# A change to a kernel

A Trainium2 kernel in raw Bass. Each change is traced through the code before it is run; then its result is given, and at the end why.

## The inputs

From the reference program:

~~~python
kernel_name = 'mk_conv_preact_d2_conv_nchw384_r4_25cd39'
_drawn_inputs = setup_inputs
def setup_inputs(seed: int=0):
    np.random.seed(seed)
    _w = jnp.asarray
    def _rec_inputs():
        import jax
        import jax.numpy as jnp
        _gk = jax.random.key(seed)
        x = -0.0002221 + 1 * jax.random.normal(jax.random.fold_in(_gk, 1), (16, 96, 16, 16), jnp.float32)
        return x
    x = _rec_inputs()
    def _L0_conv_setup():
        import jax, jax.numpy as jnp
        import numpy as np
        from jax import lax
        NUM_HEADS = 8
        EPS = 1e-12
        def _l2norm(t):
            n = jnp.sqrt(jnp.sum(t * t, axis=-1, keepdims=True))
            return t / jnp.maximum(n, EPS)
        key = jax.random.key(seed)
        k1, k2, k3, k4 = jax.random.split(key, 4)
        b, c, h, w = (16, 96, 16, 16)
        x = jax.random.normal(k1, (b, c, h, w), dtype=jnp.float32)
        w_qkv = jax.random.normal(k2, (3 * c, c), dtype=jnp.float32) * (1.0 / np.sqrt(c))
        w_dw = jax.random.normal(k3, (3 * c, 1, 3, 3), dtype=jnp.float32) * (1.0 / 3.0)
        w_proj = jax.random.normal(k4, (c, c), dtype=jnp.float32) * (1.0 / np.sqrt(c))
        temperature = jnp.ones((1, NUM_HEADS, 1, 1), dtype=jnp.float32)
        return {'x': x, 'w_qkv': w_qkv, 'w_dw': w_dw, 'w_proj': w_proj, 'temperature': temperature}
    _L0_conv_all = _L0_conv_setup()
    _L0_conv_in = {k: v for k, v in _L0_conv_all.items() if k in ('w_qkv', 'w_dw', 'w_proj', 'temperature')}
    del _L0_conv_all
    def _L1_conv_setup():
        import jax, jax.numpy as jnp
        import numpy as np
        B, C, H, W = (32, 96, 28, 28)
        E, HID, K = (4, 96, 2)
        key = jax.random.key(seed)
        ks = jax.random.split(key, 5)
        x = jax.random.normal(ks[0], (B, C, H, W), jnp.float32)
        gate_w = jax.random.normal(ks[1], (C, E), jnp.float32) * 0.02
        gate_b = jnp.zeros((E,), jnp.float32)
        w1 = jax.random.normal(ks[2], (E, HID, C), jnp.float32) * 0.02
        b1 = jnp.zeros((E, HID), jnp.float32)
        w2 = jax.random.normal(ks[3], (E, C, HID), jnp.float32) * 0.02
        b2 = jnp.zeros((E, C), jnp.float32)
        return {'x': x, 'gate_w': gate_w, 'gate_b': gate_b, 'w1': w1, 'b1': b1, 'w2': w2, 'b2': b2}
    _L1_conv_all = _L1_conv_setup()
    _L1_conv_in = {k: v for k, v in _L1_conv_all.items() if k in ('gate_w', 'gate_b', 'w1', 'b1', 'w2', 'b2')}
    del _L1_conv_all
    return {'x': x, 'L0_conv_w_qkv': _L0_conv_in['w_qkv'], 'L0_conv_w_dw': _L0_conv_in['w_dw'], 'L0_conv_w_proj': _L0_conv_in['w_proj'], 'L0_conv_temperature': _L0_conv_in['temperature'], 'L1_conv_gate_w': _L1_conv_in['gate_w'], 'L1_conv_gate_b': _L1_conv_in['gate_b'], 'L1_conv_w1': _L1_conv_in['w1'], 'L1_conv_b1': _L1_conv_in['b1'], 'L1_conv_w2': _L1_conv_in['w2'], 'L1_conv_b2': _L1_conv_in['b2']}
def setup_inputs(seed=0):
    import zlib
    import numpy as np
    out = dict(_drawn_inputs(seed))
    spreads = {'L0_conv_temperature': (1.0, 0.6),
     'L1_conv_gate_b': (0.0, 0.8),
     'L1_conv_b1': (0.0, 0.335),
     'L1_conv_b2': (0.0, 0.1)}
    factors = {'L1_conv_gate_w': 8.0}
    for name, (base, spread) in spreads.items():
        noise = np.random.default_rng([zlib.crc32(name.encode()), seed]).standard_normal(out[name].shape)
        drawn = base * np.exp(spread * noise) if base else spread * noise
        out[name] = jnp.asarray(drawn.astype(out[name].dtype))
    for name, factor in factors.items():
        out[name] = (out[name] * factor).astype(out[name].dtype)
    return out
~~~

## The kernel

This version passes the check below. Parts that the changes do not touch are left out, as marked.

~~~python
from contextlib import ExitStack
import concourse.bass as bass
from concourse import mybir
ALU = mybir.AluOpType
ACT = mybir.ActivationFunctionType
AX = mybir.AxisListType
F32 = mybir.dt.float32
F16 = mybir.dt.float16
BF16 = mybir.dt.bfloat16
B, C, H, W = 16, 96, 16, 16
HW = H * W
PAIRS = B // 2
T = 2 * HW
TILES = T // 128
TAPS = 9
HEADS = 8
D = C // HEADS
GROUP = C // 32
EXPERTS = 4
ED = EXPERTS * C
MT = ED // 128
QK = 2 * C
GN_EPS = 1e-5
L2_EPS = 1e-12
X_SCALE = 16.0
W_SCALE = 16.0
TINY = 1e-20
URANK = 6
U = 2 * URANK
VP = W + 2
VLEN = H * VP
PACKS = 6
NT = PAIRS * TILES
EARLY = 4 * TILES
HT = PAIRS * MT
CHAIN_COLS = [(0, 2), (2, 6), (6, 10), (10, 16), (16, 20), (20, 24), (24, 28), (28, 30), (30, 32)]
TURN_CHAIN = {0: 1, 1: 2, 3: 3, 4: 4, 6: 5}
X_CHAIN = [0, 1, 1, 2, 2, 3, 3, 3]
Y_CHAIN = [4, 4, 5, 5, 6, 6, 7, 8]
STATS_BEFORE = [1, 3, 5, 9, 10, 12, 14, 15, 16]
RELU_DVE = (2, 14, 17)
CONSTS = [("ident", 128), ("avg", C), ("dev", C), ("head", C), ("slot", D), ("tri", 16),
          ("sel", 2), ("part", 3)]
CONST_AT = {}
# ... lines 45 to 48 left out
CONST_W = _at
def build(nc, x, w_qkv, w_dw, w_proj, temperature, gate_w, gate_b, w1, b1, w2, b2, consts, out):
    ctx = ExitStack()
    with ctx:
        def sb(name, shape, dt=F32):
            return ctx.enter_context(nc.sbuf_tensor(name, shape, dt))
        def sem(name):
            return ctx.enter_context(nc.semaphore(name))
        cst = sb("cst", [128, CONST_W])
        def const(name, parts):
            a, b = CONST_AT[name]
            return cst[0:parts, a:b]
# ... lines 61 to 102 left out
        mv = sb("mv", [C, 32, 2])
        dev2 = sb("dev2", [C, 32])
        var_dev = sb("var_dev", [C, 32])
        var_eps = sb("var_eps", [C, 32])
        rstd = sb("rstd", [C, 32])
        shift = sb("shift", [C, 32])
# ... lines 109 to 146 left out
        beaten = sb("beaten", [128, NT, 16])
        rank = sb("rank", [128, NT, EXPERTS])
        chosen = sb("chosen", [128, 2, NT, EXPERTS])
        present = sb("present", [128, 3, 2, EXPERTS])
        top_all = sb("top_all", [128, 2, NT, EXPERTS])
        top = sb("top", [128, 2, NT])
        top_diff = sb("top_diff", [128, NT])
        top_exp = sb("top_exp", [128, NT])
# ... lines 155 to 180 left out
        def ps(name, width=512):
            return ctx.enter_context(nc.psum_tensor(name, [128, width], F32))
        qk_ps = [ps("qk_ps0"), ps("qk_ps1")]
        v_ps = ps("v_ps", 1024)
        sc_ps = ps("sc_ps")
        small_ps = ps("small_ps")
# ... lines 187 to 190 left out
        coef_ps = hid_ps[0:3]
        y_ps = [mix_ps[:, :], v_bank[1]]
        uT_bank = [sc_ps, out_ps, sc_ps, out_ps]
        MEAN, DEVI, VAR = 0, 32, 64
        SQ, RK = QK, QK + 4
        COUNT, BIAS = 0, 64
        def logit_ps(p):
# ... lines 198 to 223 left out
        dev_ready = sem("dev_ready")
# ... lines 225 to 227 left out
        rstd_ready = sem("rstd_ready")
        norm_done = sem("norm_done")
# ... lines 230 to 250 left out
        rk_taken = sem("rk_taken")
# ... lines 252 to 264 left out
        logit_free = sem("logit_free")
# ... lines 266 to 273 left out
        top_exp_ready = sem("top_exp_ready")
        present_ready = sem("present_ready")
# ... lines 276 to 282 left out
        u_ready = sem("u_ready")
        uT_done = sem("uT_done")
        u_taken = sem("u_taken")
# ... lines 286 to 291 left out
        out_dram = out.rearrange("(i b) c h w -> i c b (h w)", b=2)
        def wait(eng, s, value):
            if value > 0:
                eng.wait_ge(s, value)
        def chunk(c):
            return slice(0, EARLY) if c == 0 else slice(EARLY, NT)
        def pair_packed(i):
            return 16 * PACKS * (i // 2 if i % 2 == 0 else (i + 1) // 2)
        def inner(t, dx):
            return t[0:C, dx, :, 1:H + 1, :]
# ... lines 302 to 307 left out
        def by_dve(h):
            return sum(1 for n in RELU_DVE if n <= h)
# ... lines 310 to 314 left out
        def gate_beaten(eng, c):
            t = chunk(c)
            eng.wait_ge(compared, 3 * c + 1)
            eng.tensor_tensor(tied[:, t, :], ties[:, t, :],
                              const("tri", 128).unsqueeze(1).broadcast_to([128, t.stop - t.start, 16]), ALU.mult)\
               .then_inc(compared, 1)
            eng.wait_ge(compared, 3 * c + 2)
            eng.tensor_tensor(beaten[:, t, :], tied[:, t, :],
                              beats[:, t, :, :].rearrange("p t e j -> p t (e j)"), ALU.add).then_inc(compared, 1)
# ... lines 324 to 375 left out
        def _(eng):
# ... lines 377 to 395 left out
            def take_qk(i, b):
                eng.wait_ge(tile_done, TILES * i + 2 * b + 2)
                wait(eng, gram_done, i)
                src = qk_ps[b][:, 0:2 * QK].rearrange("p (t o) -> p t o", t=2)
                eng.copy(qk_sb[:, 2 * b:2 * b + 2, :], src)
                eng.activation(qk_sq[:, 2 * b:2 * b + 2, :], src, ACT.Square).then_inc(qk_taken, 1)
            def square_dev(k):
                lo, hi = CHAIN_COLS[k]
                eng.wait_ge(mean_ready, k + 1)
                eng.activation(dev2[:, lo:hi], small_ps[0:C, DEVI + lo:DEVI + hi], ACT.Square).then_inc(dev_ready, 1)
            def normalise(i):
                p = i % 2
                eng.wait_ge(norm_done, X_CHAIN[i] + 1)
                wait(eng, lo_mid, i - 1)
                for b in range(2):
                    a = eng.activation(xs[p][:, b * HW:(b + 1) * HW], x_sb[:, i, b * HW:(b + 1) * HW], ACT.Identity,
# ... lines 412 to 430 left out
            def heads_exp(a):
                eng.wait_ge(max_ready, a + 1)
                for b in range(2):
                    e = eng.activation(sc_exp[:, b, :], sc_qk[:, b, :], ACT.Exp, bias=neg_max[:, b:b + 1],
                                       accum_out=sc_sum[:, b:b + 1])
                e.then_inc(exp_ready, 1)
            def take_mix(a):
                eng.wait_ge(mix_done, a + 1)
                wait(eng, out_done, a)
                eng.copy(mix_sb[:, :, :], mix_ps[0:C, 0:QK].rearrange("p (b o) -> p b o", b=2)).then_inc(mix_ready, 1)
            def normalise2(i):
                at = 16 + 2 * i
                eng.wait_ge(norm_done, Y_CHAIN[i] + 1)
                wait(eng, gate_done, i - 3)
                wait(eng, xn2_lo_ready, i - 3)
                for b in range(2):
                    a = eng.activation(xn2[i % 4][:, b * HW:(b + 1) * HW], x_sb[:, i, b * HW:(b + 1) * HW],
                                       ACT.Identity, scale=rstd[:, at + b:at + b + 1], bias=shift[:, at + b:at + b + 1])
                a.then_inc(xn2_ready, 1)
                eng.wait_ge(xn2_ready, i + 1)
                eng.copy(xn2_hi[:, i, :], xn2[i % 4][:, :]).then_inc(xn2_hi_ready, 1)
            def relu(h):
                m, n = h // MT, h % MT
                eng.wait_ge(hid_done, h + 1)
                eng.activation(hidden[:, m, n, :], hid_ps[h % 4], ACT.Relu, bias=b1_scaled[:, n:n + 1])\
                   .then_inc(hid_by_act, 1)
            def gate_exps(c):
                eng.wait_ge(g_in_ready, c + 1)
                eng.activation(g_exp[:, chunk(c), :], g_in[:, chunk(c), :], ACT.Exp).then_inc(g_exp_ready, 1)
            def top_exps(c):
                eng.wait_ge(top_diff_ready, c + 1)
                eng.activation(top_exp[:, chunk(c)], top_diff[:, chunk(c)], ACT.Exp).then_inc(top_exp_ready, 1)
            def take_u(n):
                eng.wait_ge(uT_done, n + 1)
                eng.copy(u_sb[:, n * 1024:(n + 1) * 1024],
                         uT_bank[n][0:U, :].bitcast(BF16)[:, 0:1024]).then_inc(u_taken, 1)
            square_dev(0)
            normalise(0)
# ... lines 469 to 473 left out
            for i in range(PAIRS):
# ... lines 475 to 488 left out
                take_qk(i, 0)
                if i >= 5:
                    normalise2(i - 5)
                if i == 0:
                    copy_late()
                if i == PAIRS - 1:
                    normalise2(3)
                if i >= 1:
                    heads_exp(i - 1)
            take_qk(7, 1)
            take_mix(6)
            relu(0)
            square_dev(6)
            relu(1)
            relu(3)
            normalise2(4)
            heads_exp(7)
            square_dev(7)
            relu(4)
            take_mix(7)
            relu(5)
            relu(6)
            gate_exps(0)
            relu(7)
            normalise2(5)
            square_dev(8)
            relu(8)
            normalise2(6)
            relu(9)
            relu(10)
            relu(11)
            normalise2(7)
            top_exps(0)
            relu(12)
            relu(13)
            gate_exps(1)
            relu(15)
            relu(16)
            take_u(0)
            for h in range(18, HT):
                relu(h)
            eng.wait_ge(bias_done, 1)
            eng.copy(bias32[:, :], small_ps[0:U, BIAS:BIAS + C]).then_inc(bias_copied, 1)
            take_u(1)
            top_exps(1)
            take_u(2)
            take_u(3)
        @block.gpsimd
        def _(eng):
# ... lines 538 to 552 left out
            def low_xn2(i):
                eng.wait_ge(xn2_hi_ready, i + 1)
                eng.tensor_tensor(xn2_lo[:, i, :], xn2[i % 4][:, :], xn2_hi[:, i, :], ALU.subtract)\
                   .then_inc(xn2_lo_ready, 1)
            def sum_squares(a):
                sq = qk_sq[:, :, :].rearrange("p (b h) o -> p b h o", b=2)
                eng.wait_ge(qk_taken, 2 * a + 2)
                eng.tensor_tensor(sq_sum[:, :, :], sq[:, :, 0, :], sq[:, :, 1, :], ALU.add).then_inc(sq_ready, 1)
            def head_rnorm(a):
                eng.wait_ge(norm2_ready, a + 1)
                eng.tensor_tensor(rnorm[:, :], norm2[:, :], minus_half[:, 0:4], ALU.pow).then_inc(rnorm_ready, 1)
            def root(k):
                lo, hi = CHAIN_COLS[k]
                eng.wait_ge(eps_ready, k + 1)
                eng.tensor_tensor(rstd[:, lo:hi], var_eps[:, lo:hi], minus_half[:, 0:hi - lo], ALU.pow)\
                   .then_inc(rstd_ready, 1)
# ... lines 569 to 579 left out
                    root(TURN_CHAIN[i])
                if i >= 5:
                    low_xn2(i - 5)
            sum_squares(7)
            head_rnorm(7)
            root(6)
            low_xn2(3)
            root(7)
            low_xn2(4)
            gate_beaten(eng, 0)
            root(8)
            low_xn2(5)
            low_xn2(6)
            low_xn2(7)
            steps = [0]
            def step(ins):
                steps[0] += 1
                ins.then_inc(bias_step, 1)
                eng.wait_ge(bias_step, steps[0])
# ... lines 599 to 611 left out
        def _(eng):
# ... lines 613 to 626 left out
            def conv_taps(i, n, first, last):
# ... lines 628 to 659 left out
                if last == TAPS:
                    mm.then_inc(tile_done, 1)
            def keep_warm(n, to=qk_ps[1]):
                for _ in range(n):
                    eng.matmul(to[:, 0:128], ones[:, :], ones[:, :], start=True, stop=True)
            def norm_means(k, gates):
                lo, hi = CHAIN_COLS[k]
                eng.wait_ge(mv_ready, k + 1)
                wait(eng, norm_done, k)
                wait(eng, logit_free, gates)
                if k == 0:
                    eng.wait_ge(in_c, 16)
                eng.matmul(small_ps[0:C, MEAN + lo:MEAN + hi], const("avg", C), mv[:, lo:hi, 0], start=True, stop=True)
                eng.matmul(small_ps[0:C, DEVI + lo:DEVI + hi], const("dev", C), mv[:, lo:hi, 0], start=True, stop=True)\
                   .then_inc(mean_ready, 1)
            def norm_vars(k):
                lo, hi = CHAIN_COLS[k]
                eng.wait_ge(vd_ready, k + 1)
                eng.matmul(small_ps[0:C, VAR + lo:VAR + hi], const("avg", C), var_dev[:, lo:hi], start=True, stop=True)\
                   .then_inc(var_ready, 1)
            def project_v(i):
                p = i % 2
                eng.wait_ge(hi_mid, i + 1)
                eng.wait_ge(lo_mid, i + 1)
                wait(eng, tap_done, 8 * i)
                if i == 0:
                    eng.wait_ge(wv_set, 2)
                    eng.wait_ge(v_zero, 1)
                for b in range(2):
                    to = v_bank[b][0:C, VP:VP + VLEN].rearrange("c (h w) -> c h w", w=VP)[:, :, 2:VP]
                    for n, (wt, xt) in enumerate(((wv_hi, x_a), (wv_lo, x_a), (wv_hi, x_lo))):
                        mm = eng.matmul(to, wt[:, :], inner(xt[p], 1)[:, b], start=(n == 0), stop=(n == 2))
                mm.then_inc(v_ready, 1)
            def gram(a):
                eng.wait_ge(qk_taken, 2 * a + 2)
                wait(eng, rk_taken, a)
                for b in range(2):
                    for h in range(2):
                        eng.matmul(sc_ps[0:C, b * C:(b + 1) * C], qk_sb[:, 2 * b + h, 0:C],
                                   qk_sb[:, 2 * b + h, C:QK], start=(h == 0), stop=(h == 1))
            def norms(a):
                eng.wait_ge(sq_ready, a + 1)
                if a == 0:
                    eng.wait_ge(ones_set, 2)
                for b in range(2):
                    for kind in range(2):
                        at = SQ + 2 * kind + b
                        mm = eng.matmul(sc_ps[0:C, at:at + 1], sq_sum[:, b, kind * C:(kind + 1) * C],
                                        ones[:, 0:1], start=True, stop=True)
                mm.then_inc(gram_done, 1)
            def spread_rk(a):
                eng.wait_ge(diag_ready, a + 1)
                eng.matmul(sc_ps[0:C, RK:RK + 2 * D], const("head", C), k_diag[:, :, :].rearrange("p b e -> p (b e)"),
                           start=True, stop=True).then_inc(rk_done, 1)
            def mix_heads(a):
                eng.wait_ge(attn_ready, a + 1)
                if a == 0:
                    eng.wait_ge(late_set, 2)
                    eng.wait_ge(w1_lo_set, 1)
                for b in range(2):
                    mm = eng.matmul(mix_ps[0:C, b * C:(b + 1) * C], attn[:, b, :], wprojT[:, :], start=True, stop=True)
                mm.then_inc(mix_done, 1)
            def apply_mix(a):
                eng.wait_ge(mix_ready, a + 1)
                eng.wait_ge(tap_done, 8 * (a + 1))
                wait(eng, x1_done, a)
                for b in range(2):
                    mm = eng.matmul(out_ps[0:C, b * HW:(b + 1) * HW], mix_sb[:, b, :],
                                    v_acc[a % 3][:, b, :].rearrange("c (h w) -> c h w", w=VP)[:, :, 0:W],
                                    start=True, stop=True)
                mm.then_inc(out_done, 1)
            def gate(p, chains, mixes):
                eng.wait_ge(xn2_ready, p + 1)
                wait(eng, logit_free, p)
                if p < 3:
                    eng.wait_ge(norm_done, chains)
                else:
                    eng.wait_ge(mix_ready, mixes)
                for t in range(TILES):
                    mm = eng.matmul(logit_ps(p)[:, 4 * t:4 * t + 4], xn2[p % 4][:, t * 128:(t + 1) * 128],
                                    gate_w_sb[:, :], start=True, stop=True)
                mm.then_inc(gate_done, 1)
            def first(h):
                m, n = h // MT, h % MT
                if h >= 4:
                    wait_hidden_taken(eng, h - 4)
                elif h < 2:
                    eng.wait_ge(qk_taken, 2 * PAIRS - 1 + h)
                else:
                    eng.wait_ge(tap_done, 8 * PAIRS)
                if n == 0:
                    eng.wait_ge(xn2_lo_ready, m + 1)
                to = hid_ps[h % 4]
                eng.matmul(to, w1_hi[:, n, :], xn2_hi[:, m, :], start=True, stop=False)
                eng.matmul(to, w1_lo[:, n, :], xn2_hi[:, m, :], start=False, stop=False)
                eng.matmul(to, w1_hi[:, n, :], xn2_lo[:, m, :], start=False, stop=True).then_inc(hid_done, 1)
# ... lines 756 to 762 left out
            for i in range(PAIRS):
# ... lines 764 to 786 left out
                if i == 0:
                    prepare_late()
                if i >= 5:
                    gate(i - 5, {5: 5, 6: 6, 7: 6}[i], 0)
                if i + 1 < PAIRS:
                    project_v(i + 1)
            first(0)
            mix_heads(6)
            gram(7)
            norm_means(6, 3)
            first(1)
            norms(7)
            apply_mix(6)
            norm_vars(6)
            first(2)
            first(3)
            spread_rk(7)
            first(4)
            norm_means(7, 3)
            first(5)
            mix_heads(7)
            norm_vars(7)
            first(6)
            apply_mix(7)
            gate(3, 0, 8)
            first(7)
            gate(4, 0, 8)
            first(8)
            norm_means(8, 3)
            gate(5, 0, 8)
            first(9)
            norm_vars(8)
            first(10)
            gate(6, 0, 8)
            first(11)
            first(12)
            first(13)
            gate(7, 0, 8)
            first(14)
            def turn_u(n):
                for s in range(8):
                    mm = eng.transpose(uT_bank[n][0:U, :].bitcast(BF16)[:, s * 128:(s + 1) * 128],
                                       u_tok[:, 8 * n + s, :], ident_bf[:, :])
                mm.then_inc(uT_done, 1)
            eng.wait_ge(u_ready, 1)
            eng.wait_ge(rk_taken, PAIRS)
            eng.wait_ge(x1_done, PAIRS)
            turn_u(0)
            turn_u(1)
            for h in (15, 16, 17, 18):
                first(h)
            eng.wait_ge(present_ready, 1)
            eng.wait_ge(norm_done, 9)
            both = present[:, 2, :, :]
            eng.matmul(small_ps[0:U, COUNT:COUNT + 2 * EXPERTS], ones[:, 0:U], both.rearrange("p r e -> p (r e)"),
                       start=True, stop=True)
            for r in range(2):
# ... lines 844 to 886 left out
            eng.wait_ge(spread_ready, 1)
            eng.wait_ge(u_taken, 1)
            for m in range(MT):
                coef(0, m)
            keep_warm(3, mix_ps[:, 256:512])
            eng.wait_ge(u_taken, 2)
            second(0)
            second(1)
            eng.wait_ge(u_ready, 2)
            turn_u(2)
            turn_u(3)
            second(2)
            eng.wait_ge(u_taken, 4)
            for i in range(3, PAIRS - 1):
                second(i)
            last_second(PAIRS - 1)
        @block.vector
        def _(eng):
# ... lines 905 to 990 left out
            def x_stats(i):
                eng.wait_ge(in_x[i], 16)
                image_stats(i, 2 * i)
            def x1_stats(i):
                eng.wait_ge(x1_done, i + 1)
                image_stats(i, 16 + 2 * i)
            def channel_means(k):
                eng.wait_ge(stats_done, STATS_BEFORE[k])
                for at in range(*CHAIN_COLS[k]):
                    s = eng.bn_aggr(mv[:, at, :], stats[:, at, :])
                s.then_inc(mv_ready, 1)
            def add_dev(k):
                lo, hi = CHAIN_COLS[k]
                eng.wait_ge(mv_ready, k + 1)
                eng.wait_ge(dev_ready, k + 1)
                eng.tensor_tensor(var_dev[:, lo:hi], mv[:, lo:hi, 1], dev2[:, lo:hi], ALU.add).then_inc(vd_ready, 1)
            def add_eps(k):
                lo, hi = CHAIN_COLS[k]
                eng.wait_ge(var_ready, k + 1)
                eng.tensor_scalar(var_eps[:, lo:hi], small_ps[0:C, VAR + lo:VAR + hi], GN_EPS, X_SCALE ** -2,
                                  ALU.add, ALU.mult).then_inc(eps_ready, 1)
            def make_shift(k):
                lo, hi = CHAIN_COLS[k]
                eng.wait_ge(rstd_ready, k + 1)
                eng.scalar_tensor_tensor(out=shift[:, lo:hi], in0=small_ps[0:C, MEAN + lo:MEAN + hi], scalar=-1.0,
                                         in1=rstd[:, lo:hi], op0=ALU.mult, op1=ALU.mult).then_inc(norm_done, 1)
            OUTER = [(dy, dx) for dy in (-1, 0, 1) for dx in (-1, 0, 1) if (dy, dx) != (0, 0)]
            def taps(i, lo, hi):
                if lo == 0:
                    eng.wait_ge(v_init, i + 1)
# ... lines 1021 to 1026 left out
            def add_mix(a):
                eng.wait_ge(out_done, a + 1)
                eng.tensor_tensor(x_sb[:, a, :], x_sb[:, a, :], out_ps[0:C, :], ALU.add).then_inc(x1_done, 1)
# ... lines 1030 to 1040 left out
            def head_factors(a):
                eng.wait_ge(rnorm_ready, a + 1)
                eng.tensor_tensor(k_diag[:, :, :], const("slot", C).unsqueeze(1).broadcast_to([C, 2, D]),
                                  rnorm[:, 2:4].unsqueeze(2).broadcast_to([C, 2, D]), ALU.mult)\
                   .then_inc(diag_ready, 1)
                eng.tensor_scalar(q_fac[:, :], rnorm[:, 0:2], temp_sb[:, 0:1], None, ALU.mult).then_inc(qfac_set, 1)
            def head_max(a):
                eng.wait_ge(rk_done, a + 1)
                eng.wait_ge(picked_set, a + 1)
                eng.tensor_tensor(sc_k[:, :, :], picked[:, :, :],
                                  sc_ps[0:C, RK:RK + 2 * D].rearrange("p (b e) -> p b e", b=2), ALU.mult)\
                   .then_inc(rk_taken, 1)
                eng.wait_ge(rk_taken, a + 1)
                eng.wait_ge(qfac_set, a + 1)
                wait(eng, exp_ready, a)
                eng.tensor_tensor(sc_qk[:, :, :], sc_k[:, :, :], q_fac[:, :].unsqueeze(2).broadcast_to([C, 2, D]),
                                  ALU.mult).then_inc(score_set, 1)
                eng.wait_ge(score_set, a + 1)
                eng.tensor_reduce(neg_max[:, :], sc_qk[:, :, :], AX.X, ALU.max, negate=True).then_inc(max_ready, 1)
            def head_attn(a):
                eng.wait_ge(exp_ready, a + 1)
                eng.reciprocal(sc_rec[:, :], sc_sum[:, :]).then_inc(rec_set, 1)
                eng.wait_ge(rec_set, a + 1)
                wait(eng, mix_done, a)
                for b in range(2):
                    s = eng.scalar_tensor_tensor(out=attn[:, b, :].rearrange("p (h e) -> p h e", h=HEADS),
                                                 in0=sc_exp[:, b, :].unsqueeze(1).broadcast_to([C, HEADS, D]),
                                                 scalar=sc_rec[:, b:b + 1],
                                                 in1=const("head", C).rearrange("p (h e) -> p h e", h=HEADS),
                                                 op0=ALU.mult, op1=ALU.mult)
                s.then_inc(attn_ready, 1)
            def take_logits(p):
                eng.wait_ge(gate_done, p + 1)
                eng.scalar_tensor_tensor(
                    out=logits[:, p, :, :], in0=logit_ps(p).rearrange("p (t e) -> p t e", t=TILES),
                    scalar=1.0 / X_SCALE, in1=gate_b_sb[:, :].unsqueeze(1).broadcast_to([128, TILES, EXPERTS]),
                    op0=ALU.mult, op1=ALU.add).then_inc(logit_free, 1)
            def relu(h):
                m, n = h // MT, h % MT
                eng.wait_ge(hid_done, h + 1)
                eng.tensor_scalar(hidden[:, m, n, :], hid_ps[h % 4], b1_scaled[:, n:n + 1], 0.0, ALU.add, ALU.max)\
                   .then_inc(hid_by_dve, 1)
            steps = [0]
            def step(ins):
                steps[0] += 1
                ins.then_inc(g_step, 1)
                eng.wait_ge(g_step, steps[0])
            def gate_logits(c):
                t = chunk(c)
                flat = logits[:, :, :, :].rearrange("p i t e -> p (i t) e")[:, t, :]
                eng.wait_ge(logit_free, EARLY // TILES if c == 0 else PAIRS)
                step(eng.tensor_reduce(g_max[:, t], flat, AX.X, ALU.max))
                eng.tensor_tensor(g_in[:, t, :], flat, g_max[:, t].unsqueeze(2).broadcast_to(list(flat.shape)),
                                  ALU.subtract).then_inc(g_in_ready, 1)
            def gate_compare(c):
                t = chunk(c)
                every = [128, t.stop - t.start, EXPERTS, EXPERTS]
                score_j = g_exp[:, t, :].unsqueeze(2).broadcast_to(every)
                score_e = g_exp[:, t, :].unsqueeze(3).broadcast_to(every)
                eng.wait_ge(g_exp_ready, c + 1)
                eng.tensor_tensor(beats[:, t, :, :], score_j, score_e, ALU.is_gt)
                eng.tensor_tensor(ties[:, t, :].rearrange("p t (e j) -> p t e j", e=EXPERTS), score_j, score_e,
                                  ALU.is_equal).then_inc(compared, 1)
            def gate_rank(c):
                t = chunk(c)
                eng.wait_ge(compared, 3 * c + 3)
                step(eng.tensor_reduce(rank[:, t, :], beaten[:, t, :].rearrange("p t (e j) -> p t e j", e=EXPERTS),
                                       AX.X, ALU.add))
            def gate_present(c):
                t = chunk(c)
                eng.tensor_scalar(chosen[:, 0, t, :], rank[:, t, :], 0.0, None, ALU.is_equal)
                step(eng.tensor_scalar(chosen[:, 1, t, :], rank[:, t, :], 1.0, None, ALU.is_equal))
                step(eng.tensor_reduce(present[:, c, :, :], chosen[:, :, t, :].rearrange("p r t e -> p r e t"),
                                       AX.X, ALU.max))
                if c == 1:
                    eng.tensor_tensor(present[:, 2, :, :], present[:, 0, :, :], present[:, 1, :, :], ALU.max)\
                       .then_inc(present_ready, 1)
            def gate_scores(c):
                t = chunk(c)
                n = t.stop - t.start
                step(eng.tensor_reduce(g_sum[:, t], g_exp[:, t, :], AX.X, ALU.add))
                step(eng.reciprocal(g_rec[:, t], g_sum[:, t]))
                step(eng.tensor_tensor(g_prob[:, t, :], g_exp[:, t, :],
                                       g_rec[:, t].unsqueeze(2).broadcast_to([128, n, EXPERTS]), ALU.mult))
                step(eng.tensor_tensor(top_all[:, :, t, :], chosen[:, :, t, :],
                                       g_prob[:, t, :].unsqueeze(1).broadcast_to([128, 2, n, EXPERTS]), ALU.mult))
                step(eng.tensor_reduce(top[:, :, t], top_all[:, :, t, :], AX.X, ALU.add))
                eng.tensor_tensor(top_diff[:, t], top[:, 1, t], top[:, 0, t], ALU.subtract).then_inc(top_diff_ready, 1)
            def gate_weights(c):
                t = chunk(c)
                eng.wait_ge(top_exp_ready, c + 1)
                step(eng.tensor_scalar(top_den[:, t], top_exp[:, t], 1.0, None, ALU.add))
                step(eng.reciprocal(top_w[:, 0, t], top_den[:, t]))
                step(eng.tensor_tensor(top_w[:, 1, t], top_exp[:, t], top_w[:, 0, t], ALU.mult))
            def gate_parts(c):
                t = chunk(c)
                n = t.stop - t.start
                step(eng.tensor_copy(tw_hi[:, :, t], top_w[:, :, t]))
                step(eng.tensor_tensor(tw_rest[:, :, t], top_w[:, :, t], tw_hi[:, :, t], ALU.subtract))
                step(eng.tensor_copy(tw_mid[:, :, t], tw_rest[:, :, t]))
                step(eng.tensor_tensor(tw_lo[:, :, t], tw_rest[:, :, t], tw_mid[:, :, t], ALU.subtract))
                for part, at, k in ((tw_hi, 0, 3), (tw_mid, 3, 2), (tw_lo, 5, 1)):
                    s = eng.tensor_copy(
                        u_tok[:, t, :].rearrange("p t (r u) -> p r t u", r=2)[:, :, :, at:at + k],
                        part[:, :, t].unsqueeze(3).broadcast_to([128, 2, n, k]))
                s.then_inc(u_ready, 1)
# ... lines 1147 to 1172 left out
            for i in range(1, PAIRS):
# ... lines 1174 to 1189 left out
                head_max(i - 1)
                if i >= 2:
                    add_mix(i - 2)
                    x1_stats(i - 2)
                head_attn(i - 1)
                if i == 1:
                    x_stats(5)
                if i == 2:
# ... lines 1198 to 1200 left out
                    channel_means(TURN_CHAIN[i + 1])
                if i >= 5:
                    take_logits(i - 5)
            channel_means(6)
            head_norms(7)
            add_dev(6)
            head_scores(7)
            add_mix(6)
            x1_stats(6)
            head_factors(7)
            add_eps(6)
            channel_means(7)
            head_max(7)
            make_shift(6)
            relu(2)
            head_attn(7)
            add_dev(7)
            add_eps(7)
            add_mix(7)
            x1_stats(7)
            channel_means(8)
            make_shift(7)
            take_logits(3)
            gate_logits(0)
            take_logits(4)
            add_dev(8)
            gate_compare(0)
            take_logits(5)
            add_eps(8)
            gate_rank(0)
            gate_present(0)
            make_shift(8)
            gate_scores(0)
            take_logits(6)
            gate_weights(0)
            gate_parts(0)
            take_logits(7)
            gate_logits(1)
            relu(14)
            gate_compare(1)
            gate_beaten(eng, 1)
            gate_rank(1)
            gate_present(1)
            relu(17)
            eng.wait_ge(count_done, 1)
            eng.tensor_scalar(on_rows[:, :], small_ps[0:U, COUNT:COUNT + 2 * EXPERTS], 1.0, None, ALU.min)
            eng.tensor_scalar(on_cols[:, :], small_ps[0:EXPERTS, 16:16 + U], 1.0, None, ALU.min)\
# ... lines 1248 to 1255 left out
            def mix(i):
                wait(eng, y_done, i - 1)
                for m in range(MT):
                    wait_hidden_taken(eng, MT * i + m)
                    eng.wait_ge(coef_done, MT * i + m + 1)
                    eng.tensor_tensor(h_mixed[i % 2][:, m, :], hidden[:, i, m, :], coef_ps[m], ALU.mult)\
                       .then_inc(mixed_done, 1)
            def add(i):
                eng.wait_ge(y_done, i + 1)
                wait(eng, stored[i % 2], 16 * (i // 2))
                eng.tensor_tensor(out_sb[i % 2][:, :], x_sb[:, i, :], y_ps[i % 2][0:C, :], ALU.add)\
                   .then_inc(y_taken, 1)
            mix(0)
            gate_scores(1)
            mix(1)
            gate_weights(1)
            gate_parts(1)
            add(0)
            mix(2)
            add(1)
            for i in range(3, PAIRS):
# ... lines 1277 to 1301 left out
_INS = ["x", "L0_conv_w_qkv", "L0_conv_w_dw", "L0_conv_w_proj", "L0_conv_temperature", "L1_conv_gate_w",
        "L1_conv_gate_b", "L1_conv_w1", "L1_conv_b1", "L1_conv_w2", "L1_conv_b2"]
def kernel(**inputs):
# ... lines 1305 to 1310 left out
    for name, a in named:
        arrays[f"in_{name}"] = a
        args.append(nc.dram_tensor(f"in_{name}", a.shape, mybir.dt.from_np(a.dtype), kind="ExternalInput").ap())
    out = nc.dram_tensor("out_0", (B, C, H, W), F32, kind="ExternalOutput").ap()
# ... lines 1315 to 1318 left out
~~~

## The check

Each version is built for the chip and then run in the instruction-level simulator with its race detector on. The run must end, and the outputs must be finite and agree with the reference within bounds. A version can fail by a data race, a semaphore race, a deadlock, NaN or inf, wrong values, a read of memory that it has not written, or a refusal by the build. The simulator fills memory that was never written with NaN and refuses most reads of bytes that still belong to an earlier tile.

## Change 1, to the kernel above

~~~diff
--- before.py
+++ after.py
@@ -31,14 +31,15 @@
 VLEN = H * VP
 PACKS = 6
 NT = PAIRS * TILES
-EARLY = 4 * TILES
+CHUNKS = [(0, 2), (2, 5), (5, PAIRS)]
+SCORED = [(0, 2), (2, PAIRS)]
 HT = PAIRS * MT
-CHAIN_COLS = [(0, 2), (2, 6), (6, 10), (10, 16), (16, 20), (20, 24), (24, 28), (28, 30), (30, 32)]
-TURN_CHAIN = {0: 1, 1: 2, 3: 3, 4: 4, 6: 5}
+CHAIN_COLS = [(0, 2), (2, 6), (6, 10), (10, 16), (16, 20), (20, 24), (24, 26), (26, 30), (30, 32)]
+TURN_CHAIN = {0: 1, 1: 2, 3: 3, 4: 4, 6: 5, 7: 6}
 X_CHAIN = [0, 1, 1, 2, 2, 3, 3, 3]
-Y_CHAIN = [4, 4, 5, 5, 6, 6, 7, 8]
-STATS_BEFORE = [1, 3, 5, 9, 10, 12, 14, 15, 16]
-RELU_DVE = (2, 14, 17)
+Y_CHAIN = [4, 4, 5, 5, 6, 7, 7, 8]
+STATS_BEFORE = [1, 3, 5, 9, 10, 12, 13, 15, 16]
+RELU_DVE = (2, 4, 6, 8, 13, 15)
 CONSTS = [("ident", 128), ("avg", C), ("dev", C), ("head", C), ("slot", D), ("tri", 16),
           ("sel", 2), ("part", 3)]
 CONST_AT = {}
@@ -147,7 +148,7 @@
         beaten = sb("beaten", [128, NT, 16])
         rank = sb("rank", [128, NT, EXPERTS])
         chosen = sb("chosen", [128, 2, NT, EXPERTS])
-        present = sb("present", [128, 3, 2, EXPERTS])
+        present = sb("present", [128, 5, 2, EXPERTS])
         top_all = sb("top_all", [128, 2, NT, EXPERTS])
         top = sb("top", [128, 2, NT])
         top_diff = sb("top_diff", [128, NT])
@@ -294,7 +295,9 @@
             if value > 0:
                 eng.wait_ge(s, value)
         def chunk(c):
-            return slice(0, EARLY) if c == 0 else slice(EARLY, NT)
+            return slice(CHUNKS[c][0] * TILES, CHUNKS[c][1] * TILES)
+        def scored(c):
+            return slice(SCORED[c][0] * TILES, SCORED[c][1] * TILES)
         def pair_packed(i):
             return 16 * PACKS * (i // 2 if i % 2 == 0 else (i + 1) // 2)
         def inner(t, dx):
@@ -447,6 +450,7 @@
                     a = eng.activation(xn2[i % 4][:, b * HW:(b + 1) * HW], x_sb[:, i, b * HW:(b + 1) * HW],
                                        ACT.Identity, scale=rstd[:, at + b:at + b + 1], bias=shift[:, at + b:at + b + 1])
                 a.then_inc(xn2_ready, 1)
+            def high_xn2(i):
                 eng.wait_ge(xn2_ready, i + 1)
                 eng.copy(xn2_hi[:, i, :], xn2[i % 4][:, :]).then_inc(xn2_hi_ready, 1)
             def relu(h):
@@ -459,7 +463,7 @@
                 eng.activation(g_exp[:, chunk(c), :], g_in[:, chunk(c), :], ACT.Exp).then_inc(g_exp_ready, 1)
             def top_exps(c):
                 eng.wait_ge(top_diff_ready, c + 1)
-                eng.activation(top_exp[:, chunk(c)], top_diff[:, chunk(c)], ACT.Exp).then_inc(top_exp_ready, 1)
+                eng.activation(top_exp[:, scored(c)], top_diff[:, scored(c)], ACT.Exp).then_inc(top_exp_ready, 1)
             def take_u(n):
                 eng.wait_ge(uT_done, n + 1)
                 eng.copy(u_sb[:, n * 1024:(n + 1) * 1024],
@@ -489,48 +493,51 @@
                 take_qk(i, 0)
                 if i >= 5:
                     normalise2(i - 5)
+                    high_xn2(i - 5)
                 if i == 0:
                     copy_late()
                 if i == PAIRS - 1:
                     normalise2(3)
+                    high_xn2(3)
                 if i >= 1:
                     heads_exp(i - 1)
             take_qk(7, 1)
             take_mix(6)
+            gate_exps(0)
             relu(0)
-            square_dev(6)
+            normalise2(4)
             relu(1)
+            heads_exp(7)
+            high_xn2(4)
+            take_mix(7)
             relu(3)
-            normalise2(4)
-            heads_exp(7)
             square_dev(7)
-            relu(4)
-            take_mix(7)
             relu(5)
-            relu(6)
-            gate_exps(0)
+            square_dev(8)
+            gate_exps(1)
+            normalise2(5)
+            normalise2(6)
+            normalise2(7)
+            high_xn2(5)
             relu(7)
-            normalise2(5)
-            square_dev(8)
-            relu(8)
-            normalise2(6)
+            top_exps(0)
             relu(9)
             relu(10)
+            high_xn2(6)
+            gate_exps(2)
             relu(11)
-            normalise2(7)
-            top_exps(0)
             relu(12)
-            relu(13)
-            gate_exps(1)
-            relu(15)
+            high_xn2(7)
+            relu(14)
+            take_u(0)
             relu(16)
-            take_u(0)
+            relu(17)
             for h in range(18, HT):
                 relu(h)
             eng.wait_ge(bias_done, 1)
             eng.copy(bias32[:, :], small_ps[0:U, BIAS:BIAS + C]).then_inc(bias_copied, 1)
+            top_exps(1)
             take_u(1)
-            top_exps(1)
             take_u(2)
             take_u(3)
         @block.gpsimd
@@ -580,14 +587,14 @@
                     root(TURN_CHAIN[i])
                 if i >= 5:
                     low_xn2(i - 5)
+            low_xn2(3)
             sum_squares(7)
             head_rnorm(7)
-            root(6)
-            low_xn2(3)
+            gate_beaten(eng, 0)
+            low_xn2(4)
             root(7)
-            low_xn2(4)
-            gate_beaten(eng, 0)
             root(8)
+            gate_beaten(eng, 1)
             low_xn2(5)
             low_xn2(6)
             low_xn2(7)
@@ -716,6 +723,8 @@
                 if a == 0:
                     eng.wait_ge(late_set, 2)
                     eng.wait_ge(w1_lo_set, 1)
+                if a == PAIRS - 1:
+                    eng.wait_ge(logit_free, 4)
                 for b in range(2):
                     mm = eng.matmul(mix_ps[0:C, b * C:(b + 1) * C], attn[:, b, :], wprojT[:, :], start=True, stop=True)
                 mm.then_inc(mix_done, 1)
@@ -790,39 +799,36 @@
                     gate(i - 5, {5: 5, 6: 6, 7: 6}[i], 0)
                 if i + 1 < PAIRS:
                     project_v(i + 1)
+            gram(7)
+            mix_heads(6)
             first(0)
-            mix_heads(6)
-            gram(7)
-            norm_means(6, 3)
+            norms(7)
             first(1)
-            norms(7)
             apply_mix(6)
-            norm_vars(6)
+            spread_rk(7)
             first(2)
             first(3)
-            spread_rk(7)
+            gate(3, 0, 7)
             first(4)
+            eng.wait_ge(rk_taken, PAIRS)
+            keep_warm(2, sc_ps[:, 256:512])
+            mix_heads(7)
+            first(5)
+            apply_mix(7)
             norm_means(7, 3)
-            first(5)
-            mix_heads(7)
+            gate(4, 0, 8)
             norm_vars(7)
             first(6)
-            apply_mix(7)
-            gate(3, 0, 8)
+            norm_means(8, 3)
             first(7)
-            gate(4, 0, 8)
+            norm_vars(8)
             first(8)
-            norm_means(8, 3)
+            first(9)
             gate(5, 0, 8)
-            first(9)
-            norm_vars(8)
-            first(10)
             gate(6, 0, 8)
-            first(11)
-            first(12)
-            first(13)
             gate(7, 0, 8)
-            first(14)
+            for h in (10, 11, 12, 13, 14, 15):
+                first(h)
             def turn_u(n):
                 for s in range(8):
                     mm = eng.transpose(uT_bank[n][0:U, :].bitcast(BF16)[:, s * 128:(s + 1) * 128],
@@ -832,12 +838,11 @@
             eng.wait_ge(rk_taken, PAIRS)
             eng.wait_ge(x1_done, PAIRS)
             turn_u(0)
-            turn_u(1)
-            for h in (15, 16, 17, 18):
+            for h in (16, 17, 18):
                 first(h)
-            eng.wait_ge(present_ready, 1)
+            eng.wait_ge(present_ready, 2)
             eng.wait_ge(norm_done, 9)
-            both = present[:, 2, :, :]
+            both = present[:, 4, :, :]
             eng.matmul(small_ps[0:U, COUNT:COUNT + 2 * EXPERTS], ones[:, 0:U], both.rearrange("p r e -> p (r e)"),
                        start=True, stop=True)
             for r in range(2):
@@ -889,15 +894,17 @@
             for m in range(MT):
                 coef(0, m)
             keep_warm(3, mix_ps[:, 256:512])
+            second(0)
+            eng.wait_ge(u_ready, 2)
+            turn_u(1)
+            turn_u(2)
             eng.wait_ge(u_taken, 2)
-            second(0)
             second(1)
-            eng.wait_ge(u_ready, 2)
-            turn_u(2)
+            eng.wait_ge(u_taken, 3)
             turn_u(3)
-            second(2)
-            eng.wait_ge(u_taken, 4)
-            for i in range(3, PAIRS - 1):
+            for i in range(2, PAIRS - 1):
+                if i == 5:
+                    eng.wait_ge(u_taken, 4)
                 second(i)
             last_second(PAIRS - 1)
         @block.vector
@@ -1088,7 +1095,7 @@
             def gate_logits(c):
                 t = chunk(c)
                 flat = logits[:, :, :, :].rearrange("p i t e -> p (i t) e")[:, t, :]
-                eng.wait_ge(logit_free, EARLY // TILES if c == 0 else PAIRS)
+                eng.wait_ge(logit_free, CHUNKS[c][1])
                 step(eng.tensor_reduce(g_max[:, t], flat, AX.X, ALU.max))
                 eng.tensor_tensor(g_in[:, t, :], flat, g_max[:, t].unsqueeze(2).broadcast_to(list(flat.shape)),
                                   ALU.subtract).then_inc(g_in_ready, 1)
@@ -1113,10 +1120,14 @@
                 step(eng.tensor_reduce(present[:, c, :, :], chosen[:, :, t, :].rearrange("p r t e -> p r e t"),
                                        AX.X, ALU.max))
                 if c == 1:
-                    eng.tensor_tensor(present[:, 2, :, :], present[:, 0, :, :], present[:, 1, :, :], ALU.max)\
+                    eng.tensor_tensor(present[:, 3, :, :], present[:, 0, :, :], present[:, 1, :, :], ALU.max)\
+                       .then_inc(present_ready, 1)
+                if c == 2:
+                    eng.wait_ge(present_ready, 1)
+                    eng.tensor_tensor(present[:, 4, :, :], present[:, 2, :, :], present[:, 3, :, :], ALU.max)\
                        .then_inc(present_ready, 1)
             def gate_scores(c):
-                t = chunk(c)
+                t = scored(c)
                 n = t.stop - t.start
                 step(eng.tensor_reduce(g_sum[:, t], g_exp[:, t, :], AX.X, ALU.add))
                 step(eng.reciprocal(g_rec[:, t], g_sum[:, t]))
@@ -1127,13 +1138,13 @@
                 step(eng.tensor_reduce(top[:, :, t], top_all[:, :, t, :], AX.X, ALU.add))
                 eng.tensor_tensor(top_diff[:, t], top[:, 1, t], top[:, 0, t], ALU.subtract).then_inc(top_diff_ready, 1)
             def gate_weights(c):
-                t = chunk(c)
+                t = scored(c)
                 eng.wait_ge(top_exp_ready, c + 1)
                 step(eng.tensor_scalar(top_den[:, t], top_exp[:, t], 1.0, None, ALU.add))
                 step(eng.reciprocal(top_w[:, 0, t], top_den[:, t]))
                 step(eng.tensor_tensor(top_w[:, 1, t], top_exp[:, t], top_w[:, 0, t], ALU.mult))
             def gate_parts(c):
-                t = chunk(c)
+                t = scored(c)
                 n = t.stop - t.start
                 step(eng.tensor_copy(tw_hi[:, :, t], top_w[:, :, t]))
                 step(eng.tensor_tensor(tw_rest[:, :, t], top_w[:, :, t], tw_hi[:, :, t], ALU.subtract))
@@ -1190,8 +1201,12 @@
                 head_max(i - 1)
                 if i >= 2:
                     add_mix(i - 2)
+                if i == PAIRS - 1:
+                    head_attn(i - 1)
+                if i >= 2:
                     x1_stats(i - 2)
-                head_attn(i - 1)
+                if i < PAIRS - 1:
+                    head_attn(i - 1)
                 if i == 1:
                     x_stats(5)
                 if i == 2:
@@ -1201,47 +1216,50 @@
                     channel_means(TURN_CHAIN[i + 1])
                 if i >= 5:
                     take_logits(i - 5)
-            channel_means(6)
+            gate_logits(0)
+            gate_compare(0)
             head_norms(7)
-            add_dev(6)
             head_scores(7)
+            head_factors(7)
+            head_max(7)
             add_mix(6)
+            take_logits(3)
+            head_attn(7)
             x1_stats(6)
-            head_factors(7)
-            add_eps(6)
             channel_means(7)
-            head_max(7)
-            make_shift(6)
+            gate_rank(0)
+            gate_present(0)
             relu(2)
-            head_attn(7)
+            add_mix(7)
             add_dev(7)
-            add_eps(7)
-            add_mix(7)
             x1_stats(7)
             channel_means(8)
+            add_eps(7)
+            take_logits(4)
+            gate_logits(1)
+            add_dev(8)
             make_shift(7)
-            take_logits(3)
-            gate_logits(0)
-            take_logits(4)
-            add_dev(8)
-            gate_compare(0)
-            take_logits(5)
+            relu(4)
             add_eps(8)
-            gate_rank(0)
-            gate_present(0)
+            gate_compare(1)
             make_shift(8)
             gate_scores(0)
+            relu(6)
+            take_logits(5)
             take_logits(6)
+            take_logits(7)
+            gate_logits(2)
+            gate_rank(1)
+            gate_present(1)
+            gate_compare(2)
+            gate_beaten(eng, 2)
+            gate_rank(2)
+            gate_present(2)
             gate_weights(0)
             gate_parts(0)
-            take_logits(7)
-            gate_logits(1)
-            relu(14)
-            gate_compare(1)
-            gate_beaten(eng, 1)
-            gate_rank(1)
-            gate_present(1)
-            relu(17)
+            relu(8)
+            relu(13)
+            relu(15)
             eng.wait_ge(count_done, 1)
             eng.tensor_scalar(on_rows[:, :], small_ps[0:U, COUNT:COUNT + 2 * EXPERTS], 1.0, None, ALU.min)
             eng.tensor_scalar(on_cols[:, :], small_ps[0:EXPERTS, 16:16 + U], 1.0, None, ALU.min)\
@@ -1267,9 +1285,9 @@
                    .then_inc(y_taken, 1)
             mix(0)
             gate_scores(1)
-            mix(1)
             gate_weights(1)
             gate_parts(1)
+            mix(1)
             add(0)
             mix(2)
             add(1)
~~~

### Trace

1. The diff, hunk by hunk.
- Constants: `EARLY` goes; `CHUNKS` has three parts and `SCORED` two. Chain 6 becomes columns 24:26 and chain 7 becomes 26:30. `TURN_CHAIN` gains `7: 6`. `Y_CHAIN`, `STATS_BEFORE` and `RELU_DVE` change.
- `present` grows from 3 to 5 slots.
- `chunk` is rewritten and `scored` added.
- ACT: `high_xn2` is split from `normalise2`; `top_exps` uses `scored`; the tail is reordered (`relu`, `square_dev`, `gate_exps`, `take_u`).
- GpSimd: the tail is reordered, `root(6)` leaves it, and `gate_beaten(eng, 1)` moves here.
- PE: `mix_heads(7)` waits for `logit_free` 4. The tail is reordered, with a `keep_warm` on `sc_ps[:, 256:512]`. `turn_u`/`second` waits are moved.
- DVE: `gate_logits` waits on `CHUNKS[c][1]`; `gate_present` gets slots 3 and 4; `gate_scores`/`weights`/`parts` use `scored`; `head_attn(6)` moves ahead of `x1_stats(5)`; the tail is reordered; `mix(1)` moves after `gate_parts(1)`.

2. Do the column and stats counts fit? Eight `x_stats` plus x1 pairs 0..4 make 13, and pair 4 owns columns 24:26, which is chain 6. Chain 7 holds pairs 5 and 6 with 15 stats, chain 8 holds pair 7 with 16. `Y_CHAIN` = 6, 7, 7, 8 for pairs 4..7 matches. At the end of DVE turn 6, `x1_stats(4)` has been issued, so `channel_means(TURN_CHAIN[i + 1])` can reach 13. The loop's guard and its add_dev/add_eps/make_shift lines are left out. The counts close.

3. Does the `compared` numbering survive three chunks? Compare 0 gives 1, and GpSimd's beaten 0 gives 2 and 3. `gate_rank(0)` waits for 3 before DVE issues compare 1. `gate_rank(1)` waits for 6 before compare 2, and `gate_beaten(eng, 2)` on DVE waits for 7 and 8. No foreign increment can meet a wait. `present` slots 0, 1, 2 are each followed by `step`. Slot 3 increments `present_ready`, and `eng.wait_ge(present_ready, 1)` precedes its read. PE waits for 2 before reading slot 4. Closed.

4. Are the xn2 buffers overwritten before `high_xn2` and `low_xn2` read them? Pairs 4..7 use buffers 0, 1, 2, 3. `normalise2(7)` waits for `gate_done` 4 and `xn2_lo_ready` 4, which are the gate and low part of pair 3. Nothing later reuses buffers 0..3 before `high_xn2(5..7)`. Closed.

5. Can the early `gate(3, 0, 7)` clash in its logit bank? It waits for `mix_ready` 7. `mix_heads(7)` waits for `logit_free` 4, met by `take_logits(3)`, which DVE issues before `head_attn(7)`. `logit_ps` is left out, but the waits suit a home in `mix_ps` for p >= 3. The new `keep_warm` follows `rk_taken` 8. It writes columns 256:384 of `sc_ps`, and the DVE reads of picked and RK are complete by then. Closed.

6. Is `gate(2)` ordered against chain 6, now in turn 7? It waits for `{5: 5, 6: 6, 7: 6}[i]`, thus `norm_done` 6, while chain 6 is finished only at 7. `normalise2(2)` also waits only for 6. If `logit_ps(2)` is in `small_ps`, PE's write may meet DVE's read of MEAN in `make_shift(6)`. The Trainium skill's PSUM page says two engines on one bank and quadrant at once raise a collision, even at different addresses. Whether `spread_rk(6)` or another loop wait orders the two lies in left-out lines. Possible, not established.

7. Does the PE tail progress through its first half? `gram(7)` waits for `qk_taken` 16 and `rk_taken` 7, both reachable. `mix_heads(6)` waits for `attn_ready` 7, from DVE turn 7. ACT's `take_mix(6)` follows, then `gate_exps(0)`, which needs `g_in_ready` 1 from DVE's `gate_logits(0)`. DVE's `gate_compare(0)` gets its exps, then `head_norms(7)` can follow `norms(7)`. `first(2)` and `first(3)` need `tap_done` 64 and `first(4)` needs ACT's relu 0. Then `mix_heads(7)`, `first(5)` and `apply_mix(7)` run, with `heads_exp(7)` and `take_mix(7)` on ACT. No cycle so far.

8. Chain 7 on three queues. PE `norm_means(7, 3)` waits for `mv_ready` 8, `norm_done` 7 and `logit_free` 3, all available, and sets `mean_ready` to 8. ACT after `relu(3)` does `square_dev(7)`, setting `dev_ready` to 8. DVE `add_dev(7)` sets `vd_ready` to 8. PE `gate(4, 0, 8)` and `norm_vars(7)` follow, giving `var_ready` 8. DVE then has `x1_stats(7)`, `channel_means(8)` (`mv_ready` 9), `add_eps(7)`, `take_logits(4)` and `gate_logits(1)`.

9. Can the next DVE line run? The new order is
`gate_logits(1)`
`add_dev(8)`
`make_shift(7)`.
`add_dev(8)` executes `eng.wait_ge(dev_ready, k + 1)`, so it needs `dev_ready` 9. Each `square_dev` gives one increment and the ninth is `square_dev(8)` on ACT, which waits with `eng.wait_ge(mean_ready, k + 1)` for 9. That increment comes only from PE's `norm_means(8, 3)`, which executes `wait(eng, norm_done, k)`, hence `norm_done` >= 8. `norm_done` rises by one per `make_shift`: chains 0..6 give 7, and the eighth is `make_shift(7)`, which stands behind `add_dev(8)` on DVE's own queue.

10. Is there another way out? DVE passes its waits in program order, and no printed helper except `make_shift` increments `norm_done`. In the earlier version `make_shift(7)` stood before `add_dev(8)`, so the cycle was open there. Even counting all earlier chains complete, `norm_done` stays at 7. The cycle DVE `add_dev(8)` -> ACT `square_dev(8)` -> PE `norm_means(8)` -> DVE `make_shift(7)` is closed on every schedule.

11. The later places. `second(0)` is released by `u_taken` 1 and `turn_u(1)` by `u_ready` 2, which `gate_parts(1)` sets after `mix(0)`. `turn_u(2)` reuses `sc_ps` after take 0; `turn_u(3)` reuses `out_ps` after take 1. `second` and `coef` are left out, but the printed waits suit coefficients one pair ahead. Execution does not reach these.

12. Weighing. The bank conflict of step 6 is possible and depends on left-out lines. The cycle of step 9 rests wholly on printed waits and is certain. The forecast is that DVE, ACT and PE stop around chain 8 and the run never ends.

Verdict before the run: it deadlocks (chance of passing: 2 in 100).

### Result

The version failed with a data race.

~~~text
PsumBankConflict: PSUM bank conflict (core 0): PE WRITE(small_ps) and the earlier DVE READ(small_ps) both use PSUM bank 5, partitions 0-31, and nothing orders them: the earlier instruction is DVE instruction #248 and engine PE is only synchronized with DVE instructions through #244.
Prior Instruction I-2511 : DVE TensorScalarPtr wait:S[rstd_ready]>=7 out=[dt.float32@shift_set+24:[[32, 96], [1, 2]]] in=[dt.float32@small_ps_set+24:[[512, 96], [1, 2]], -1, dt.float32@rstd_set+24:[[32, 96], [1, 2]]] op0=AluOpType.mult reverse0=False op1=AluOpType.mult reverse1=False apply_transpose=False is_tensor_scalar_addr=False is_scalar_tensor_tensor=True is_tensor_tensor_scan=False negate_second_output=False  update:S[norm_done]++1
Current Instruction I-1683 :  PE Matmult wait:S[norm_done]>=6 out=[dt.float32@small_ps_set+128:[[512, 128], [1, 4]]] in=[dt.float32@gate_w_sb_set:[[4, 96], [1, 4]], dt.float32@xn2_2_set:[[512, 96], [1, 128]]] start_tensor_calc=True stop_tensor_calc=True tile_size=(128, 128) tile_position=(0, 0) 
~~~

## Trying a fix

Step 6's suspicion holds: PE's `gate(2)`, waiting `norm_done` >= 6, writes `small_ps` unordered with DVE #248, `make_shift(6)`; PE is synchronized through #244. The wait must be 7. Step 9's cycle is a second fault: `make_shift(7)` must precede `add_dev(8)`.

~~~diff
--- before.py
+++ after.py
@@ -797,5 +797,5 @@
                     prepare_late()
                 if i >= 5:
-                    gate(i - 5, {5: 5, 6: 6, 7: 6}[i], 0)
+                    gate(i - 5, {5: 5, 6: 6, 7: 7}[i], 0)
                 if i + 1 < PAIRS:
                     project_v(i + 1)
@@ -1238,6 +1238,6 @@
             take_logits(4)
             gate_logits(1)
+            make_shift(7)
             add_dev(8)
-            make_shift(7)
             relu(4)
             add_eps(8)
~~~

With 7, `gate(2)` follows the seventh `make_shift`, as `gate(1)` follows the sixth. The swap gives `norm_means(8, 3)` its `norm_done` 8 before DVE waits for `dev_ready` 9. The new wait could close a cycle only if turn 7's left-out lines need something after `gate(2)`, which is unlikely. The larger risk is a bank conflict or wait in the left-out tail, such as `second` and `coef`, that the first stop hid. Chance of passing: 83 in 100.

The patched version passed the check.

The patched version passed in the simulator; it was not run on a chip. The run shows that `gate(2)` is now ordered and that left-out lines of turn 7 close no cycle with the wait for 7. The swap was never run alone, so only the printed waits prove its need. Both cures keep the new chains and chunks. Given up are any overlap of `gate(2)` with `make_shift(6)`, and `add_dev(8)` ahead of `make_shift(7)`.

## Why change 1 failed

The deciding rule, on the Trainium skill's PSUM page, is that two engines on one bank and quadrant must be ordered, at disjoint columns too. The page reports `PSUM_COLLISION` and mostly wrong read data when accesses coincide, so a chip is exposed.

Before the change, 6 covered all the loop's chains; chain 6 ran in the tail, where `norm_means(6, 3)` waited for `take_logits(2)`.

The trace in hindsight. Step 6 had the pair and the number 7, but closed as "Possible, not established". Step 12 then ranked the cycle first because it was certain, although gate 2 runs in turn 7, before the tail.

The printed code showed more. `if p < 3:` with `norm_done`, and `norm_means` waiting on `logit_free`, made `small_ps` the likely home of the logits of gates 0..2. The map entries 6 for turns 6 and 7 equal the old count of chains through those turns, and `7: 6` in `TURN_CHAIN` makes the last one 7.

The cycle of steps 9 and 10 holds by the printed waits, but no run reached it: the first stopped earlier, and the patched version has the two calls swapped.

To carry over. When a chain of PSUM work moves into another loop turn, recount every literal semaphore threshold guarding that bank in that turn and in the code after it. Rank a missing order by where it executes, ahead of a later deadlock.
